# A change to a kernel

A Trainium2 kernel in Tile for eight cores. Each change is traced through the code before it is run; then its result is given, and at the end why.

## The reference

~~~python
import numpy as np
import jax
import jax.numpy as jnp
def _softmax(x, axis=-1):
    return jax.nn.softmax(x, axis=axis)
def _gelu(x):
    return jax.nn.gelu(x, approximate=True)
def _silu(x):
    return jax.nn.silu(x)
def _sigmoid(x):
    return jax.nn.sigmoid(x)
def _layernorm(x, axis=-1, eps=1e-05):
    m = jnp.mean(x, axis=axis, keepdims=True)
    v = jnp.var(x, axis=axis, keepdims=True)
    return (x - m) / jnp.sqrt(v + eps)
def _scatter_add(tgt, idx, src, axis=0):
    return tgt.at[idx].add(src)
def _segment_sum(src, seg, n):
    return jax.ops.segment_sum(src, seg, n)
kernel_name = 'mk_rec_standalone_d1_rec_r8_a2f685'
def setup_float32(seed: int=0):
    np.random.seed(seed)
    _w = jnp.asarray
    def _rec_inputs():
        import jax
        import jax.numpy as jnp
        _rk = jax.random.key(0)
        r_entity_idxs = jax.random.bernoulli(jax.random.fold_in(_rk, 1), 0.5, (1024, 12500)).astype(jnp.float32)
        return r_entity_idxs
    r_entity_idxs = _rec_inputs()
    def _L0_rec_setup():
        import jax, jax.numpy as jnp
        import numpy as np
        BATCH = 256
        N_ENTITIES = 12500
        LATENT = 128
        key = jax.random.key(0)
        k1, k2 = jax.random.split(key)
        entity_idxs = jax.random.randint(k1, (BATCH, N_ENTITIES), 0, 2).astype(jnp.float32)
        W = jax.random.normal(k2, (LATENT, N_ENTITIES), dtype=jnp.float32) * (1.0 / np.sqrt(N_ENTITIES))
        return {'entity_idxs': entity_idxs, 'W': W}
    _L0_rec_all = _L0_rec_setup()
    _L0_rec_in = {k: v for k, v in _L0_rec_all.items() if k in ('W',)}
    del _L0_rec_all
    return {'r_entity_idxs': r_entity_idxs, 'L0_rec_W': _L0_rec_in['W']}
def reference_float32(r_entity_idxs, L0_rec_W):
    import jax
    import jax.numpy as jnp
    def _L0_rec_ref(entity_idxs, W):
        import jax, jax.numpy as jnp
        import numpy as np
        BATCH = 256
        N_ENTITIES = 12500
        LATENT = 128
        entities = jnp.einsum('be,le->bl', entity_idxs, W)
        s = jnp.sum(entity_idxs, axis=1)
        s_safe = jnp.where(s != 0, s, 1.0)
        scale = jnp.where(s != 0, 1.0 / s_safe, 1.0)
        return entities * scale[:, None]
    y = _L0_rec_ref(r_entity_idxs, L0_rec_W)
    return y
_drawn_inputs = setup_float32
def setup_float32(seed=0):
    import zlib
    import numpy as np
    out = dict(_drawn_inputs(seed))
    spreads = {}
    factors = {}
    for name, (base, spread) in spreads.items():
        noise = np.random.default_rng([zlib.crc32(name.encode()), seed]).standard_normal(out[name].shape)
        drawn = base * np.exp(spread * noise) if base else spread * noise
        out[name] = jnp.asarray(drawn.astype(out[name].dtype))
    for name, factor in factors.items():
        out[name] = (out[name] * factor).astype(out[name].dtype)
    return out
def setup_inputs():
    return {k: jnp.asarray(v).astype(jnp.bfloat16) for k, v in setup_float32(0).items()}
def reference(**inputs):
    out = reference_float32(**{k: v.astype(jnp.float32) for k, v in inputs.items()})
    return jax.tree.map(lambda v: v.astype(jnp.bfloat16), out)
~~~

## The kernel

This version passes the check below.

~~~python
import concourse.bass as bass
from concourse import mybir
from concourse.libnrt import PhysicalAddress
from concourse.libnrt import ArmIdentity
from concourse.masks import make_identity
from concourse.replica_groups import get_dma_mask_from_physical
BF = mybir.dt.bfloat16
F32 = mybir.dt.float32
U32 = mybir.dt.uint32
ALU = mybir.AluOpType
ACTF = mybir.ActivationFunctionType
P = 128
E = 12500
CE = 1536
G = CE // 4
NB = 8
CB = G // 64
REM0 = 8 * CE
REM = E - REM0
GROUPS = [list(range(8))]
PE_, ACT_, POOL_, SP_, DVE_ = (
    mybir.EngineType.PE,
    mybir.EngineType.Activation,
    mybir.EngineType.Pool,
    mybir.EngineType.SP,
    mybir.EngineType.DVE,
)
def input_shard_spec():
    return {}
def kernel(tc, ins, outs):
    nc = tc.nc
    x, w, out = ins["r_entity_idxs"], ins["L0_rec_W"], outs[0]
    phys_of = {a.logical: a.pa for a in (ArmIdentity(k, n=128) for k in range(128))}
    with tc.tile_pool(name="sb", bufs=1) as sb, tc.tile_pool(
        name="ps", bufs=1, space=bass.MemoryType.PSUM
    ) as ps:
        ident = sb.tile([P, P], BF, name="ident")
        wst = sb.tile([P, 4, G], BF, name="wst")
        wtr = sb.tile([P, CB, P], U32, name="wtr")
        wt1 = sb.tile([P, CB, 2, 129], BF, name="wt1")
        xst = [sb.tile([P, 4, G], BF, name=f"xst{k}") for k in range(NB)]
        xtr = [sb.tile([P, CB, P], U32, name=f"xtr{k}") for k in range(NB)]
        xl = sb.tile([P, REM], BF, name="xl")
        wl = sb.tile([P, REM], BF, name="wl")
        xlt = sb.tile([P, 2, P], BF, name="xlt")
        wlt = sb.tile([P, 2, 129], BF, name="wlt")
        part = [sb.tile([P, 130], BF, name=f"part{k}") for k in range(NB + 1)]
        recv = [sb.tile([P, 8, 130], BF, name=f"recv{k}") for k in range(NB + 1)]
        y = [sb.tile([P, P], BF, name=f"y{k}") for k in range(NB)]
        small = sb.tile([P, NB, 4], F32, name="small")
        for t in recv:
            nc.gpsimd.memset(t[:], 0.0)
        make_identity(nc, ident[:])
        nc.gpsimd.memset(wt1[:, :, :, 128:129], 1.0)
        nc.gpsimd.memset(wlt[:, :, 128:129], 1.0)
        for arm in tc.SwitchCoreId([SP_, ACT_], n=128):
            r = arm.logical % 8
            c0 = r * CE
            engs = [nc.sync, nc.scalar]
            n = 0
            def load(dst, src):
                nonlocal n
                engs[n % 2].dma_start(out=dst, in_=src)
                n += 1
            for g in range(4):
                load(
                    wst[32 * g : 32 * g + 32, :, :],
                    w[:, c0 + g * G : c0 + (g + 1) * G].rearrange(
                        "(h i) e -> i h e", i=32
                    ),
                )
            for k in range(NB):
                for g in range(4):
                    load(
                        xst[k][32 * g : 32 * g + 32, :, :],
                        x[
                            k * P : (k + 1) * P, c0 + g * G : c0 + (g + 1) * G
                        ].rearrange("(h i) e -> i h e", i=32),
                    )
                if k == 0:
                    load(xl[:], x[r * P : (r + 1) * P, REM0:E])
                    load(wl[:], w[:, REM0:E])
        def blocks_out(t):
            return t[:].rearrange("p c (h i) -> p h c i", i=32)
        nc.vector.transpose(out=blocks_out(wtr), in_=wst[:].bitcast(U32))
        nc.scalar.copy(
            out=wt1[:, :, :, 0:128].rearrange("p c t l -> p c l t"),
            in_=wtr[:].bitcast(BF).rearrange("p c (l t) -> p c l t", t=2),
        )
        accs = [ps.tile([P, 512], F32, name=f"acc{k}", tag="acc", bufs=4) for k in range(NB)]
        def evac(k, acc):
            nc.scalar.copy(out=part[k][:, 0:128], in_=acc[:, 0:128])
            nc.scalar.copy(out=part[k][:].bitcast(F32)[:, 64:65], in_=acc[:, 128:129])
        with tc.collective(
            replica_groups=GROUPS, shared_outs=[t[:] for t in recv], sems=NB + 1
        ) as cc:
            def send(k):
                for arm in tc.SwitchCoreId([POOL_], n=128):
                    r = arm.logical % 8
                    root = phys_of[arm.logical - r]
                    if r:
                        cc.remote_dma(
                            recv[k][:, r, :],
                            part[k][:],
                            remote_sem=cc.sems[k],
                            dma_engine_mask=get_dma_mask_from_physical(
                                arm.pa.phys, root.phys
                            ),
                            pid=root.pnc,
                            routing_id=root.rid,
                        )
                    else:
                        if k == 0:
                            cc.wait_entry_barrier(synchronizes=[])
                        if k == NB:
                            nc.gpsimd.tensor_copy(recv[k][:, 0, :], part[k][:])
                        total = sum(
                            get_dma_mask_from_physical(
                                phys_of[arm.logical + s].phys, root.phys
                            ).bit_count()
                            for s in range(1, 8)
                        )
                        cc.wait_inc(cc.sems[k], total, acquire=[recv[k][:]])
            def stage(k):
                nc.vector.transpose(out=blocks_out(xtr[k]), in_=xst[k][:].bitcast(U32))
                xb = xtr[k][:].bitcast(BF).rearrange("p c (b t) -> p c t b", t=2)
                for c in range(CB):
                    for t in range(2):
                        nc.tensor.matmul(
                            accs[k][:, 0:129],
                            lhsT=xb[:, c, t, :],
                            rhs=wt1[:, c, t, :],
                            start=(c == 0 and t == 0),
                            stop=(c == CB - 1 and t == 1),
                        )
                evac(k, accs[k])
                send(k)
            def left():
                tp = ps.tile([P, 4, P], BF, name="tp")
                sizes = [128, REM - 128]
                for q, sz in enumerate(sizes):
                    nc.tensor.transpose(
                        tp[0:sz, q, :], xl[:, q * P : q * P + sz], ident[:]
                    )
                    nc.tensor.transpose(
                        tp[0:sz, 2 + q, :], wl[:, q * P : q * P + sz], ident[:]
                    )
                for q, sz in enumerate(sizes):
                    nc.scalar.copy(out=xlt[0:sz, q, :], in_=tp[0:sz, q, :])
                    nc.scalar.copy(out=wlt[0:sz, q, 0:128], in_=tp[0:sz, 2 + q, :])
                al = ps.tile([P, 512], F32, name="accl")
                for q, sz in enumerate(sizes):
                    nc.tensor.matmul(
                        al[:, 0:129],
                        lhsT=xlt[0:sz, q, :],
                        rhs=wlt[0:sz, q, :],
                        start=q == 0,
                        stop=q == 1,
                    )
                evac(NB, al)
                send(NB)
            def finish(k):
                acc = accs[k]
                srcs = [recv[k][:, r, 0:128] for r in range(1, 8)] + [recv[NB][:, k, 0:128]]
                for j, s in enumerate(srcs):
                    nc.tensor.matmul(
                        acc[:, 0:128],
                        lhsT=ident[:],
                        rhs=s,
                        start=False,
                        stop=j == 7,
                        skip_group_check=True,
                    )
                sm = small[:, k, :]
                nc.vector.reduce_sum(
                    out=sm[:, 0:1],
                    in_=recv[k][:].bitcast(F32)[:, 1:8, 64:65].rearrange("p r o -> p (r o)"),
                    axis=mybir.AxisListType.X,
                )
                nc.vector.scalar_tensor_tensor(
                    out=sm[:, 1:2],
                    in0=sm[:, 0:1],
                    scalar=recv[NB][:].bitcast(F32)[:, k, 64:65],
                    in1=part[k][:].bitcast(F32)[:, 64:65],
                    op0=ALU.add,
                    op1=ALU.add,
                )
                nc.vector.scalar_tensor_tensor(
                    out=sm[:, 2:3],
                    in0=sm[:, 1:2],
                    scalar=0.0,
                    in1=sm[:, 1:2],
                    op0=ALU.is_equal,
                    op1=ALU.add,
                )
                nc.vector.reciprocal(out=sm[:, 3:4], in_=sm[:, 2:3])
                nc.vector.tensor_scalar(
                    out=y[k][:],
                    in0=acc[:, 0:128],
                    scalar1=sm[:, 3:4],
                    scalar2=None,
                    op0=ALU.mult,
                )
                nc.sync.dma_start(out=out[k * P : (k + 1) * P, :], in_=y[k][:])
            stage(0)
            left()
            for k in range(1, NB):
                stage(k)
                if k >= 2:
                    finish(k - 2)
            finish(NB - 2)
            finish(NB - 1)
~~~

## The check

Each version is built for the chip and then run in the instruction-level simulator with its race detector on. The run must end, and the outputs must be finite and agree with the reference within bounds. A version can fail by a data race, a semaphore race, a deadlock, NaN or inf, wrong values, a read of memory that it has not written, or a refusal by the build. The simulator fills memory that was never written with NaN and refuses most reads of bytes that still belong to an earlier tile. Tile gives a tile its slot at its first write; tiles of one tag take their slots in the order in which the code first writes them, while other ready work may be reordered; a deadlock over slots is found when the kernel is built. The race detector takes semaphore waits and drains, with what follows from them, as order. Queue order serves between TensorE's matmuls and transposes, except in the row-tile case below; on another engine it does not order a compute instruction's write after an earlier compute instruction's read, whatever the distance. It also counts as data races, when nothing orders them, two engines on one PSUM bank and 32-partition quadrant, reads included; two matmuls from different row tiles of one tiling mode into one bank and quadrant; and two Pool instructions in which different Q7 cores both read or both write the same 16 partitions, the cores being counted from each operand's start partition. A wait on an engine's compute instruction covers its earlier compute instructions. Most reads of SBUF or PSUM bytes last written under another tensor's name are refused, padding included.

## Change 1, to the kernel above

~~~diff
--- before.py
+++ after.py
@@ -17,6 +17,7 @@
 CB = G // 64
 REM0 = 8 * CE
 REM = E - REM0
+LOADS = [(0, 2), (2, 2), (4, 2), (6, 1), (7, 1)]
 GROUPS = [list(range(8))]
 PE_, ACT_, POOL_, SP_, DVE_ = (
     mybir.EngineType.PE,
@@ -38,7 +39,12 @@
         wst = sb.tile([P, 4, G], BF, name="wst")
         wtr = sb.tile([P, CB, P], U32, name="wtr")
         wt1 = sb.tile([P, CB, 2, 129], BF, name="wt1")
-        xst = [sb.tile([P, 4, G], BF, name=f"xst{k}") for k in range(NB)]
+        xst = [sb.tile([P, 4 * nb, G], BF, name=f"xst{b0}") for b0, nb in LOADS]
+        xsrc = {
+            b0 + j: t[:, 4 * j : 4 * j + 4, :]
+            for t, (b0, nb) in zip(xst, LOADS)
+            for j in range(nb)
+        }
         xtr = [sb.tile([P, CB, P], U32, name=f"xtr{k}") for k in range(NB)]
         xl = sb.tile([P, REM], BF, name="xl")
         wl = sb.tile([P, REM], BF, name="wl")
@@ -48,38 +54,26 @@
         recv = [sb.tile([P, 8, 130], BF, name=f"recv{k}") for k in range(NB + 1)]
         y = [sb.tile([P, P], BF, name=f"y{k}") for k in range(NB)]
         small = sb.tile([P, NB, 4], F32, name="small")
-        for t in recv:
-            nc.gpsimd.memset(t[:], 0.0)
         make_identity(nc, ident[:])
         nc.gpsimd.memset(wt1[:, :, :, 128:129], 1.0)
         nc.gpsimd.memset(wlt[:, :, 128:129], 1.0)
-        for arm in tc.SwitchCoreId([SP_, ACT_], n=128):
+        for arm in tc.SwitchCoreId([SP_], n=128):
             r = arm.logical % 8
             c0 = r * CE
-            engs = [nc.sync, nc.scalar]
-            n = 0
-            def load(dst, src):
-                nonlocal n
-                engs[n % 2].dma_start(out=dst, in_=src)
-                n += 1
-            for g in range(4):
-                load(
-                    wst[32 * g : 32 * g + 32, :, :],
-                    w[:, c0 + g * G : c0 + (g + 1) * G].rearrange(
-                        "(h i) e -> i h e", i=32
-                    ),
-                )
-            for k in range(NB):
+            def load(dst, src, rows):
                 for g in range(4):
-                    load(
-                        xst[k][32 * g : 32 * g + 32, :, :],
-                        x[
-                            k * P : (k + 1) * P, c0 + g * G : c0 + (g + 1) * G
-                        ].rearrange("(h i) e -> i h e", i=32),
-                    )
-                if k == 0:
-                    load(xl[:], x[r * P : (r + 1) * P, REM0:E])
-                    load(wl[:], w[:, REM0:E])
+                    nc.sync.dma_start(
+                        out=dst[32 * g : 32 * g + 32, :, :],
+                        in_=src[rows, c0 + g * G : c0 + (g + 1) * G].rearrange(
+                            "(h i) e -> i h e", i=32
+                        ),
+                    )
+            load(wst[:], w, slice(0, P))
+            for j, (b0, nb) in enumerate(LOADS):
+                load(xst[j][:], x, slice(b0 * P, (b0 + nb) * P))
+                if j == 0:
+                    nc.sync.dma_start(out=xl[:], in_=x[r * P : (r + 1) * P, REM0:E])
+                    nc.sync.dma_start(out=wl[:], in_=w[:, REM0:E])
         def blocks_out(t):
             return t[:].rearrange("p c (h i) -> p h c i", i=32)
         nc.vector.transpose(out=blocks_out(wtr), in_=wst[:].bitcast(U32))
@@ -122,7 +116,7 @@
                         )
                         cc.wait_inc(cc.sems[k], total, acquire=[recv[k][:]])
             def stage(k):
-                nc.vector.transpose(out=blocks_out(xtr[k]), in_=xst[k][:].bitcast(U32))
+                nc.vector.transpose(out=blocks_out(xtr[k]), in_=xsrc[k].bitcast(U32))
                 xb = xtr[k][:].bitcast(BF).rearrange("p c (b t) -> p c t b", t=2)
                 for c in range(CB):
                     for t in range(2):
~~~

### Trace

1. The diff, hunk by hunk.
   - Constants: adds `LOADS = [(0, 2), (2, 2), (4, 2), (6, 1), (7, 1)]`.
   - Tiles: eight `xst{k}` of `[P, 4, G]` become five `[P, 4 * nb, G]`. A dict `xsrc` maps k to a four-row slice.
   - Setup: removes `for t in recv: nc.gpsimd.memset(t[:], 0.0)` over nine tiles `[P, 8, 130]`.
   - Loads: the switch covers `[SP_]` only. All loads go on `nc.sync`, and x loads cover one or two row blocks each.
   - `stage(k)`: reads `xsrc[k].bitcast(U32)` in place of `xst[k][:]`.
   - PSUM tags, semaphores, `send`, `left` and `finish` are untouched.

2. Do `LOADS` and `xsrc` cover k = 0..7 once? (0,2) gives 0 and 1, (2,2) gives 2 and 3, (4,2) gives 4 and 5, then 6 and 7. For k=0 the slice is `xst0[:, 0:4, :]`, for k=3 it is `xst2[:, 4:8, :]`, and for k=7 it is `xst7[:, 0:4, :]`. Each key has one owner. The row totals are 8+8+8+4+4 = 32, equal to 8 × 4, so the bytes are unchanged: 32 × 384 × 2 = 24576 per partition.

3. Do the loads put the same rows in the same places? G = 384. For j=0, `slice(0, 256)` with `"(h i) e -> i h e", i=32` has h = 8, giving `[32, 8, 384]`, which matches `dst[32 * g : 32 * g + 32, :, :]`. Row 128 + 32h' + i falls at h = 4 + h', which is the slice of k=1. For j=3, `slice(768, 896)` gives h = 4 and the tile has four rows. For w, `slice(0, P)` gives h = 4 into `wst`. Columns reach at most 7·1536 + 1536 = 12288 = REM0. Shapes and bounds agree.

4. Are the DMAs legal on the SP queue? They are plain copies of one dtype; those into `wst` and `xst` have contiguous runs of 384 × 2 = 768 bytes, at most 32 × 8 = 256 runs per DMA. The Trainium skill's DMA page puts the HWDGE limit at 65,535 descriptors per engine, far above this. The partition comes from dim 0 of the SBUF side. Nothing here is refused.

5. Is `xsrc[k].bitcast(U32)` a legal operand? The bf16 slice `[128, 4, 384]` becomes `[128, 4, 192]`, its start at 0 or 4 × 768 = 3072 bytes, a multiple of 4. It holds 768 words per partition, as `blocks_out(xtr[k])` does: 4 × 6 × 32. The transpose has one SBUF input, so no quadrant mismatch can occur. The bytes are written by the four DMAs with g = 0..3, under the same tile's name, and Tile tracks that as a read after write. `stage(1)` reads the upper half of `xst0`, written by the same four DMAs. This closes.

6. Do `xl` and `wl` still arrive? At j = 0 both are loaded inside the switch, before `left()` reads them. Tile's dependency on those tiles holds the transposes. Moving loads from ACT to SP changes issue time only; no removed line carried an explicit wait. This closes.

7. Now the removed memset. Who else writes `recv[k]` on each core? The lines are `cc.remote_dma(recv[k][:, r, :], part[k][:], ..., pid=root.pnc, routing_id=root.rid)` under `if r:`, and `nc.gpsimd.tensor_copy(recv[k][:, 0, :], part[k][:])` under `else` with `k == NB`. The destination core is `root`, that is, `phys_of[arm.logical - r]`.

8. By hand for the root, r = 0. For k = 0..7, rows 1..7 of `recv[k]` are written by seven senders, and `cc.wait_inc(cc.sems[k], total, acquire=[recv[k][:]])` waits for them. `recv[8]` gets row 0 from the Pool copy and rows 1..7 remotely. Row 0 of `recv[0..7]` is not written.

9. What does the root read? `finish(k)` reads `recv[k][:, r, 0:128] for r in range(1, 8)`, `recv[NB][:, k, 0:128]`, float column 64 of rows `1:8` of `recv[k]`, and float column 64 of row k of `recv[NB]`. Column 64 is bf16 128..129, sent because `part[k][:]` has 130 columns. Row 0 of `recv[0..7]` is never read. So the root reads only written bytes, and its suspicion closes.

10. By hand for core r = 3. `send(0)` writes row 3 of `recv[0]` on the root, not here. No core names core 3 as its destination, since `pid` and `routing_id` always name the root. No `wait_inc` runs in this arm. So on core 3, all nine `recv` tiles, 8 × 130 × 2 = 2080 bytes per partition each, have no writer left.

11. Does core 3 skip the read? `finish(k - 2)`, `finish(NB - 2)` and `finish(NB - 1)` stand outside any `SwitchCoreId`. The first trip, `finish(0)` after `stage(2)`, issues on every core `nc.tensor.matmul(acc[:, 0:128], lhsT=ident[:], rhs=s, ...)` with `s = recv[0][:, 1, 0:128]`. The same holds for the middle trip, `finish(4)`, and for the last, `finish(7)`. `reduce_sum` reads `recv[k]` float column 64 of rows 1..7 too. Before the change the memset supplied zeros for exactly these reads on seven cores; now none does.

12. How would that show? The bytes belong to no earlier tile, as `sb` has `bufs=1` and each `recv{k}` its own name, so they are memory never written, which the simulator fills with NaN. The check lists a read of unwritten memory as a failure. If the read were let through, the identity matmul would put NaN in `acc` and then in `y[k]` on those cores. The root's result would stay right; the printed lines do not show which cores' outputs are compared.

13. Did the memset's removal also open a race on the root? The former Pool write preceded the remote writes; with it gone there is one writer fewer. `wait_entry_barrier` and the `acquire` remain. No race is added.

14. Ranking. The load regrouping is sound in shapes, bytes and writers. The certain fault on every schedule is the read of `recv` on cores r = 1..7, which nothing writes there. Its first meeting is `finish(0)`. The forecast is a read of memory never written, with NaN as the neighbouring form of the same fault.

Verdict before the run: it reads memory that it has not written, or goes out of bounds (chance of passing: 17 in 100).

### Result

The version read memory that it had not written, or went out of bounds.

~~~text
concourse.bass_interp.WorkerFailure: Worker process crashed during simulation: 8 (exit code 1)
Worker 8 raised RuntimeError: Attempt to read data for sbuf tensor recv0_130 (id: 36) accessed memory that's uninitialized
~~~

## Trying a fix

Steps 10 to 12 found it: `recv0_130` is the tile `recv0`, read first by `finish(0)`, and cores r = 1 to 7 have no writer for it once the memset loop is gone. The same holds for all nine `recv` tiles, so the whole loop returns.

~~~diff
--- before.py
+++ after.py
@@ -55,4 +55,6 @@
         y = [sb.tile([P, P], BF, name=f"y{k}") for k in range(NB)]
         small = sb.tile([P, NB, 4], F32, name="small")
+        for t in recv:
+            nc.gpsimd.memset(t[:], 0.0)
         make_identity(nc, ident[:])
         nc.gpsimd.memset(wt1[:, :, :, 128:129], 1.0)
~~~

Every core again writes all nine `recv` tiles before the collective, in the place where the passing version did, so the entry barrier and `acquire` order the remote writes as before. Tile sizes and counts do not change. The remaining risk is a fault in the grouped loads that the early stop hid, in `xsrc` slices or the single SP queue, but their shapes, bytes and writers check out by hand. Chance of passing: 93 in 100.

The patched version passed the check.

The patch cures the fault: the bytes that `finish` reads on cores r = 1 to 7 are written again. The pass also covers the grouped loads on the SP queue, which the first run had stopped short of clearing; the patched version was not run on a chip. It gives up the part of the change that dropped the memset loop. Issuing `finish` only in the root's arm is another place to mend, untested.

## Why change 1 failed

The rule that decides the case is the check's own: a matmul's or a `reduce_sum`'s read of memory that the version has not written is refused, whether or not its result is used. Before the change, `nc.gpsimd.memset(t[:], 0.0)` was what gave `finish` defined zeros on the cores that receive nothing. The message names neither the instruction nor the worker's r; the matmuls or the `reduce_sum` of `finish(0)` are the likely readers. On a chip (not run) by the code the root's result would be unharmed, while a core with r = 1 to 7 would compute its `y` from whatever bytes its `recv` tiles hold.

The trace in hindsight. Steps 10 and 11 decided it, and they hold: no writer on a core such as r = 3, and `finish` issued on every core. Step 8's wording that `cc.wait_inc` waits is inexact: the call only declares the count, and it is the root's later reads and writes of the `recv[k]` named in `acquire` that wait for it; the step's conclusion stands. Recounted and right: 2080 bytes per `recv` tile, 24576 bytes of `xst`, 3072 as the slice start, 256 runs. Step 12's doubt is settled in one part: the simulator refused the read before any NaN reached an output. Which cores' outputs are compared is not printed. With the zeros back, the `y` of a core with r = 1 to 7 still lacks the other cores' columns, so the pass of the patched version suggests that those outputs are not compared. Step 13's claim of no added race without the memset stays untested: the first run stopped at the read, and the patched version has the memset again. The patched version's pass bears out steps 2 to 6 on the regrouped loads.

To carry over. When a change drops an initial memset of a buffer that other cores fill, list on every core the remaining writers of the bytes, and check whether the code that reads those bytes also runs on a core where they have none.
